# A change to a kernel

A Trainium2 kernel in raw Bass. Each change is traced through the code before it is run; then its result is given, and at the end why.

## The inputs

The reference program's inputs, by name, type and shape:

~~~text
L0_attn_x: float32 [8, 512, 128]
L0_attn_W_qkv: float32 [128, 384]
L0_ffn_gate_weight: float32 [32, 128]
L0_ffn_e_score_correction_bias: float32 [32]
L0_ffn_experts_gate_up: float32 [32, 128, 128]
L0_ffn_experts_down: float32 [32, 128, 64]
L0_ffn_shared_gate_w: float32 [128, 128]
L0_ffn_shared_up_w: float32 [128, 128]
L0_ffn_shared_down_w: float32 [128, 128]
L1_attn_q_w: float32 [128, 128]
L1_attn_q_b: float32 [128]
L1_attn_k_w: float32 [128, 128]
L1_attn_k_b: float32 [128]
L1_attn_v_w: float32 [128, 128]
L1_attn_v_b: float32 [128]
L1_attn_o_w: float32 [128, 128]
L1_attn_o_b: float32 [128]
L1_attn_qn_scale: float32 [128]
L1_attn_kn_scale: float32 [128]
L1_ffn_w_gate: int32 [384, 128]
L1_ffn_w_up: int32 [384, 128]
L1_ffn_w_down: int32 [128, 384]
~~~

## The kernel

This version passes the check below. Parts that the changes do not touch are left out, as marked.

~~~python
from contextlib import ExitStack
import concourse.bass as bass
from concourse import mybir
F32 = mybir.dt.float32
F32R = mybir.dt.float32r
BF16 = mybir.dt.bfloat16
U32 = mybir.dt.uint32
I32 = mybir.dt.int32
ALU = mybir.AluOpType
ACT = mybir.ActivationFunctionType
AX = mybir.AxisListType
P = 128
NB = 8
T = 512
NT = T // P
H = 16
HD = P // H
HG = 4
NG = H // HG
CT = P // HG
PARTS = 3
QKR = PARTS * PARTS * HD
QKP = 96
MXR = QKP + PARTS
# ... lines 25 to 34 left out
HID = 384
NH3 = HID // P
# ... lines 37 to 39 left out
WEIGHT_SCALE = 1.0 / 127.0
S1_N = H * NT
FB = 3
# ... lines 43 to 58 left out
BANK = {t: i % FB for i, t in enumerate(TURNS)}
# ... lines 60 to 83 left out
def layernorm_buffers(ctx, nc, name):
    def sb(n, shape):
        return ctx.enter_context(nc.sbuf_tensor(f"{name}_{n}", shape, F32))
    def sem(n):
        return ctx.enter_context(nc.semaphore(f"{name}_{n}"))
    return {"st": sb("st", [P, NT, 6]), "mv": sb("mv", [P, NT, 2]), "ve": sb("ve", [P, NT]),
            "rstd": sb("rstd", [P, NT]), "gate": sb("gate", [P, 1]),
            "dve": sem("ln_dve"), "pool": sem("ln_pool"), "x_done": sem("x_done")}
# ... lines 92 to 101 left out
def layernorm_apply(nc, dve, g, ln, b, y):
    X = g["X"]
    dve.wait_ge(ln["pool"], 2 * b + 2)
    for k in range(NT):
        ins = nc.vector.tensor_scalar(X[:, b, k, :], y[:, k, :], ln["mv"][:, k, 0:1], ln["rstd"][:, k:k + 1],
                                      ALU.subtract, ALU.mult)
# ... lines 108 to 113 left out
def split_in_parts(eng, ops, src, rest, parts, k, split, parts_done, zero=None):
# ... lines 115 to 120 left out
    ops.tensor_tensor(rest, src, parts[:, 0, :], ALU.subtract).then_inc(split, 1)
# ... lines 122 to 124 left out
    ops.tensor_tensor(parts[:, 2, :], rest, parts[:, 1, :], ALU.subtract).then_inc(parts_done, 1)
# ... lines 126 to 137 left out
def attention0(nc, g, x_t, w_qkv, load_more, more_in):
    X, ident = g["X"], g["ident"]
    scratch = [[nc.dram_tensor(f"parts_{n}{i}", [5, P, T], BF16).ap() for i in range(2)] for n in "qk"]
    with ExitStack() as ctx:
        def sb(name, shape, dt=F32):
            return ctx.enter_context(nc.sbuf_tensor("a0_" + name, shape, dt))
        def sem(name):
            return ctx.enter_context(nc.semaphore("a0_" + name))
        w = sb("w", [P, 3, P])
        xt = [sb(f"xt{i}", [P, T]) for i in range(2)]
# ... lines 148 to 161 left out
        ps_s = ctx.enter_context(nc.psum_tensor("a0_ps_s", [P, 2, UN, T], F32))
        ps_f = ctx.enter_context(nc.psum_tensor("a0_ps_f", [P, FB, T], F32))
        ps_o = ctx.enter_context(nc.psum_tensor("a0_ps_o", [P, T], F32))
        w_in, x_in, xt_in = sem("w_in"), g["x_in"], [sem(f"xt_in{i}") for i in range(2)]
        cleared = sem("cleared")
        q_done, k_done, v_done = sem("q_done"), sem("k_done"), sem("v_done")
        q_taken, k_taken, v_taken = sem("q_taken"), sem("k_taken"), sem("v_taken")
        split, parts_done = sem("split"), sem("parts_done")
        parts_out, fill_in, max_in = sem("parts_out"), sem("fill_in"), sem("max_in")
        stack_in = [sem(f"stack_in{i}") for i in range(NG)]
        s1_done, max_done = sem("s1_done"), sem("max_done")
        mt_done, mt_chain, mt_split, mt_parts = (sem(f"mt_{n}") for n in ("done", "chain", "split", "parts"))
        s2_done, exp_done, pv_done = sem("s2_done"), sem("exp_done"), sem("pv_done")
        o_taken, ot_done, rec_done, att_done, sum_done = (
            sem(n) for n in ("o_taken", "ot_done", "rec_done", "att_done", "sum_done"))
# ... lines 177 to 180 left out
        def _(sp):
            def load_xt(b, p):
                sp.dma_start(xt[p][:, :], x_t[:, bass.ds(b * T, T)]).then_inc(xt_in[p], 16)
# ... lines 184 to 245 left out
        def _(act):
            def take(dst, src, ready, value, done):
                act.wait_ge(ready, value)
                nc.scalar.activation(dst, src, ACT.Copy).then_inc(done, 1)
            def take_v(b, p):
                take(va[p][:, :, :, 0:HD],
                     ps_f[:, BANK["v"], :].rearrange("p (k h d) -> p k h d", k=NT, h=H), v_done, b + 1, v_taken)
            def take_qk(b, n):
                act.wait_ge(parts_done, 2 * b + n - 1 + PARTS_C)
                take(qk[:, n, :], ps_f[:, BANK["qk"[n]], :], (q_done, k_done)[n], b + 1, (q_taken, k_taken)[n])
# ... lines 256 to 284 left out
        def _(pe):
# ... lines 286 to 289 left out
            def turn_max(b, half_no):
                pe.wait_ge(max_done, S1_N * b + HH * NT * (half_no + 1))
                nc.tensor.transpose(ps_f[0:HH * NT, BANK[f"max{half_no}"], 0:P], nmax[:, half_no * HH:(half_no + 1) * HH, :],
                                    ident[:, :]).then_inc(mt_done, 1)
            def v_product(b, p):
                pe.wait_ge(xt_in[p], 8 * (b - p) + 16)
                for kt in range(NT):
                    mm = nc.tensor.matmul(ps_f[:, BANK["v"], kt * P:(kt + 1) * P], xt[p][:, kt * P:(kt + 1) * P],
                                          w[:, 2, :], start=True, stop=True)
                mm.then_inc(v_done, 1)
            def qk_product(b, p, n):
                pe.wait_ge(xt_in[p], 8 * (b - p) + 16)
                nc.tensor.matmul(ps_f[:, BANK["qk"[n]], :], w[:, n, :], xt[p][:, :], start=True,
                                 stop=True).then_inc((q_done, k_done)[n], 1)
            def s1(b, p, n, bank):
# ... lines 305 to 307 left out
                nc.tensor.matmul(ps_f[:, bank, :], qs[p][0:QKP, h, qt * P:(qt + 1) * P], ks[p][0:QKP, h, :],
# ... lines 309 to 353 left out
            def s2(b, p, u):
# ... lines 355 to 358 left out
                for i in range(UN):
                    h = grp * HG + pair * UN + i
                    mm = nc.tensor.matmul(ps_s[:, u % 2, i, :], ks[p][0:MXR, h, kt * P:(kt + 1) * P],
                                          qs[p][0:MXR, h, :], start=True, stop=True)
                mm.then_inc(s2_done, 1)
            def pv(b, p, e):
# ... lines 365 to 370 left out
                for j in range(HG):
                    mm = nc.tensor.matmul(ps_o[j * CT:(j + 1) * CT, :], va[p][:, kt, grp * HG + j, :],
                                          prob[:, (2 * e + j // UN) % PSLOTS, j % UN, :],
                                          start=(kt == 0), stop=(kt == NT - 1))
                mm.then_inc(pv_done, 1)
            def turn_o(b, grp):
                pe.wait_ge(o_taken, NG * b + grp + 1 + O_C)
                for qt in range(NT):
                    mm = nc.tensor.transpose(ps_f[:, BANK[f"o{grp}"], qt * P:(qt + 1) * P],
                                             osb[:, grp % 2, qt * P:(qt + 1) * P], ident[:, :])
                mm.then_inc(ot_done, 1)
# ... lines 382 to 406 left out
        def _(dve):
# ... lines 408 to 412 left out
            def reduce_max(b, n, bank):
                dve.wait_ge(s1_done, S1_N * b + n + 1)
                nc.vector.tensor_reduce(nmax[:, n // NT, n % NT:n % NT + 1], ps_f[:, bank, :], AX.X, ALU.max,
                                        negate=True).then_inc(max_done, 1)
            def split_max(b, half_no):
                k = 2 * b + half_no
                src = ps_f[0:HH * NT, BANK[f"max{half_no}"], 0:P]
# ... lines 420 to 423 left out
                nc.vector.tensor_tensor(mrest[:, :], src, mparts[:, 0, :], ALU.subtract).then_inc(mt_split, 1)
# ... lines 425 to 427 left out
                nc.vector.tensor_tensor(mparts[:, 2, :], mrest[:, :], mparts[:, 1, :],
                                        ALU.subtract).then_inc(mt_parts, 1)
            def divide(b, grp):
                o = ps_f[:, BANK[f"o{grp}"], :].rearrange("p (k j c) -> p k j c", k=NT, c=CT)
# ... lines 432 to 436 left out
                nc.vector.tensor_tensor(dst, o[:, :, :, 0:HD],
                                        rec[:, :, :].unsqueeze(3).broadcast_to([P, NT, HG, HD]),
                                        ALU.mult).then_inc(att_done, 1)
# ... lines 440 to 473 left out
            stats(NB - 1)
            layernorm_apply(nc, dve, g, ln, NB - 1, att)
        @block.gpsimd
        def _(pool):
            pool.sem_inc(parts_done, PARTS_C)
            pool.sem_inc(parts_out, OUT_C)
            def split_qk(b, n):
                pool.wait_ge(parts_out, OUT_C * b + OUT_C)
                pool.wait_ge((q_taken, k_taken)[n], b + 1)
                split_in_parts(pool, nc.gpsimd, qk[:, n, :], rest[:, n, :], parts[:, n, :, :], 2 * b + n, split,
                               parts_done, g["zero"][:, :].broadcast_to([P, T]))
            def units(b, p, u0, u1, qk_on, front, back, tail):
                if u0 == 0 and tail:
                    layernorm_pool(nc, pool, g, ln, b - 1)
                if u1 == NU and qk_on:
                    split_qk(b + 2, 0)
                    split_qk(b + 2, 1)
            walk(pool, units)
            layernorm_pool(nc, pool, g, ln, NB - 1)
def attention1(nc, g, c, xh, xl, ff):
    X, ident = g["X"], g["ident"]
    scratch = [[nc.dram_tensor(f"parts1_{n}{i}", [5, P, T], BF16).ap() for i in range(2)] for n in "qk"]
    with ExitStack() as ctx:
        def sb(name, shape, dt=F32):
            return ctx.enter_context(nc.sbuf_tensor("a1_" + name, shape, dt))
        def sem(name):
# ... lines 500 to 510 stand in the diff
        qk = sb("qk", [P, 2, T])
        rest = sb("rest", [P, T])
        parts = sb("parts", [P, 2, PARTS, T], BF16)
        qs = [sb(f"qs{i}", [P, H, T], BF16) for i in range(2)]
        ks = [sb(f"ks{i}", [P, H, T], BF16) for i in range(2)]
        va = [sb(f"va{i}", [P, NT, H, CT]) for i in range(2)]
        prob = sb("prob", [P, PSLOTS, UN, T])
        osb = sb("osb", [P, 2, T])
        rec = sb("rec", [P, NT, HG])
        att = sb("att", [P, NT, P])
        ln = layernorm_buffers(ctx, nc, "a1")
        ps_s = ctx.enter_context(nc.psum_tensor("a1_ps_s", [P, 2, UN, T], F32))
        ps_f = ctx.enter_context(nc.psum_tensor("a1_ps_f", [P, 2, T], F32))
        ps_o = ctx.enter_context(nc.psum_tensor("a1_ps_o", [P, T], F32))
# ... lines 525 to 530 stand in the diff
        at_done, at_taken, y_done, y_taken = sem("at_done"), sem("at_taken"), sem("y_done"), sem("y_taken")
        xn_done, x_turned, x_hi, x_parted = sem("xn_done"), sem("x_turned"), sem("x_hi"), sem("x_parted")
        s2_done, exp_done, pv_done = sem("s2_done"), sem("exp_done"), sem("pv_done")
        o_taken, ot_done, rec_done, att_done, sum_done = (
            sem(n) for n in ("o_taken", "ot_done", "rec_done", "att_done", "sum_done"))
        S2_C, EXP_C, PV_C, O_C, OT_C, ATT_C = NU, 2, PSLOTS // 2, 1, 2, 1
        PARTS_C, OUT_C = 2, 3 * 16
        FN = 6
        Y_C, R_C, XP_C = 1, 1, 1
        block = ctx.enter_context(nc.Block())
        @block.sync
        def _(sp):
            def parts_to_dram(b, p):
                for n, seg in ((0, 0), (1, 0), (1, 1)):
                    if seg == 0:
                        sp.wait_ge(parts_done, 2 * b + n + 1 + PARTS_C)
                    dst = scratch[n][p].rearrange("r p t -> p r t")
                    if seg == 0:
                        sp.dma_start(dst[:, 0:PARTS, :], parts[:, n, :, :]).then_inc(parts_out, 16)
                    else:
                        sp.dma_start(dst[:, PARTS:5, :], parts[:, n, 0:2, :]).then_inc(parts_out, 16)
            def stack(b, p):
                sp.wait_ge(parts_out, 48 * (b + 1) + OUT_C)
                for grp in range(NG):
                    for n, dst in ((0, qs), (1, ks)):
                        src = scratch[n][p]
                        src = bass.AP(tensor=src.tensor, offset=grp * HG * T,
# ... lines 558 to 571 left out
            for src, ints, _, _ in ff["weights"]:
                sp.dma_start(ints[:, :, :], src).then_inc(ff["in"], 16)
# ... lines 574 to 576 left out
                step(2 * i + 1, 1, True, True)
            step(NB - 2, 0, False, True)
        @block.scalar
        def _(act):
            def take(dst, src, ready, value, done):
                act.wait_ge(ready, value)
                nc.scalar.activation(dst, src, ACT.Copy).then_inc(done, 1)
            def take_o(b, grp):
                act.wait_ge(ot_done, NG * b + grp - 1 + OT_C)
                take(osb[:, grp % 2, :], ps_o[:, :], pv_done, NE * b + NT * (grp + 1) + PV_C, o_taken)
            def units(b, p, u0, u1, qk_on, front, back, tail):
                for u in range(u0, u1):
                    if back:
                        act.wait_ge(s2_done, NU * b + u + 1 + S2_C)
                        if u % 2 == 0:
                            act.wait_ge(pv_done, NE * b + u // 2 - PSLOTS // 2 + 1 + PV_C)
                        nc.scalar.activation(prob[:, u % PSLOTS, :, :], ps_s[:, u % 2, :, :], ACT.Sigmoid,
                                             scale=float(HD) ** -0.5).then_inc(exp_done, 1)
                    if u % 8 == 1 and (back if u > 8 else tail):
                        take_o(*((b, u // 8 - 1) if u > 8 else (b - 1, NG - 1)))
            act.sem_inc(exp_done, EXP_C)
            act.sem_inc(o_taken, O_C)
            walk(act, units, LOOP_U1, True)
            take_o(NB - 1, NG - 1)
        @block.tensor
        def _(pe):
# ... lines 603 to 609 stand in the diff
                    mm = nc.tensor.matmul(ps_f[:, 1, kt * P:(kt + 1) * P], xt[p][:, kt * P:(kt + 1) * P],
                                          w[:, 4, :], start=True, stop=True)
                mm.then_inc(v_done, 1)
            def front_use(b, p, k, v_too):
                if k == 0:
                    pe.wait_ge(x_step, 4 * b + 1)
                elif k == 1:
                    pe.wait_ge(xr_done, b + 1)
                    if v_too:
                        pe.wait_ge(v_taken, b)
                if k >= 2:
                    pe.wait_ge(f_taken, FN * b + max(k - 1, 2))
                if k < 2:
                    src = (xb, xr)[k]
# ... lines 624 to 630 stand in the diff
                if u % (2 * NT) == 0:
                    pe.wait_ge(stack_in[p][grp], 16 * (b - p) + 32)
                pe.wait_ge(exp_done, NU * b + u - 1 + EXP_C)
                for i in range(UN):
                    h = grp * HG + pair * UN + i
                    mm = nc.tensor.matmul(ps_s[:, u % 2, i, :], ks[p][0:QKP, h, kt * P:(kt + 1) * P],
                                          qs[p][0:QKP, h, :], start=True, stop=True)
                mm.then_inc(s2_done, 1)
            def pv(b, p, e):
                grp, kt = e // NT, e % NT
                if e == 0:
                    pe.wait_ge(v_taken, b + 1)
                if kt == 0:
                    pe.wait_ge(o_taken, NG * b + grp + O_C)
                pe.wait_ge(exp_done, NU * b + 2 * e + 2 + EXP_C)
                for j in range(HG):
                    mm = nc.tensor.matmul(ps_o[j * CT:(j + 1) * CT, :], va[p][:, kt, grp * HG + j, :],
                                          prob[:, (2 * e + j // UN) % PSLOTS, j % UN, :],
                                          start=(kt == 0), stop=(kt == NT - 1))
                mm.then_inc(pv_done, 1)
            def turn_o(b, grp):
                pe.wait_ge(o_taken, NG * b + grp + 1 + O_C)
                if grp == 0:
                    pe.wait_ge(y_taken, b + Y_C)
                elif grp == 1:
                    pe.wait_ge(x_parted, b + XP_C)
                else:
                    pe.wait_ge(att_done, NG * b + grp + ATT_C)
                for qt in range(NT):
                    mm = nc.tensor.transpose(ps_t[:, qt, :], osb[:, grp % 2, qt * P:(qt + 1) * P], ident[:, :])
                mm.then_inc(ot_done, 1)
            def turn_all(b):
                pe.wait_ge(att_done, NG * (b + 1) + ATT_C)
                for kt in range(NT):
                    mm = nc.tensor.transpose(ps_t[:, kt, :], att[:, kt, :], ident[:, :])
                mm.then_inc(at_done, 1)
            def project(b):
                pe.wait_ge(at_taken, b + 1)
                for kt in range(NT):
                    mm = nc.tensor.matmul(ps_t[:, kt, :], att_t[:, kt * P:(kt + 1) * P], w[:, 5, :],
                                          start=True, stop=True)
                mm.then_inc(y_done, 1)
            def turn_x_next(b, held):
                pe.wait_ge(xn_done, b + 1)
                pe.wait_ge(att_done, held)
                for kt in range(NT):
                    mm = nc.tensor.transpose(ps_t[:, kt, :], xn[:, kt, :], ident[:, :])
                mm.then_inc(x_turned, 1)
# ... lines 679 to 685 left out
                        s2(b, p, u)
                    if u % 2 == 1 and (back if u > 1 else tail):
                        pv(*((b, p, u // 2 - 1) if u > 1 else (b - 1, 1 - p, NE - 1)))
                    if u % 8 == TURN_AT and (back if u > 8 else tail):
                        turn_o(*((b, u // 8 - 1) if u > 8 else (b - 1, NG - 1)))
                    if u == ALL_AT and tail:
                        turn_all(b - 1)
                    if u == PROJECT_AT and tail:
                        project(b - 1)
                    if u == X_AT and tail:
                        turn_x_next(b - 1, NG * b + 1 + ATT_C)
                    if u in FRONT_AT and qk_on:
                        front_use(b + 2, p, FRONT_AT.index(u), front)
            walk(pe, units, LOOP_U1, True)
            pv(NB - 1, 1, NE - 1)
            turn_o(NB - 1, NG - 1)
            turn_all(NB - 1)
            project(NB - 1)
            pe.wait_ge(y_taken, NB + Y_C)
            turn_x_next(NB - 1, NG * NB + ATT_C)
        @block.vector
        def _(dve):
            dve.sem_inc(y_taken, Y_C)
            dve.sem_inc(x_parted, XP_C)
            dve.sem_inc(rope_done, R_C)
            dve.sem_inc(att_done, ATT_C)
# ... lines 712 to 717 stand in the diff
                dve.wait_ge(x_step, c + 1)
                nc.vector.tensor_tensor(xr[:, :, :], xb[:, :, :], xb[:, :, :], ALU.mult).then_inc(x_step, 1)
                dve.wait_ge(x_step, c + 2)
                nc.vector.tensor_reduce(ms[:, :], xr[:, :, :], AX.X, ALU.add).then_inc(x_step, 1)
                dve.wait_ge(x_step, c + 3)
                nc.vector.tensor_scalar(ms[:, :], ms[:, :], 1.0 / P, RMS_EPS, ALU.mult, ALU.add).then_inc(x_step, 1)
            def scale_x(b):
                dve.wait_ge(x_pow, b + 1)
                nc.vector.tensor_tensor(xr[:, :, :], xb[:, :, :],
# ... lines 727 to 734 stand in the diff
                    dve.wait_ge(parts_done, 2 * b + n - 1 + PARTS_C)
                    dve.wait_ge(rope_done, 2 * b + n + R_C)
                nc.vector.scalar_tensor_tensor(turned[:, k % 2, :], ps_f[:, k % 2, :], bqk[:, k - 2:k - 1],
                                               (cos, sin)[k % 2][:, :], ALU.add, ALU.mult).then_inc(f_taken, 1)
                if k % 2:
                    dve.wait_ge(f_taken, FN * b + k + 1)
                    nc.vector.tensor_tensor(qk[:, n, :], turned[:, 0, :], turned[:, 1, :],
                                            ALU.add).then_inc(rope_done, 1)
            def take_v(b, p):
                if not isinstance(b, int) or b >= 2:
                    dve.wait_ge(pv_done, NE * (b - 1) + PV_C)
                dve.wait_ge(v_done, b + 1)
                nc.vector.tensor_tensor(va[p][:, :, :, 0:HD],
                                        ps_f[:, 1, :].rearrange("p (k h d) -> p k h d", k=NT, h=H),
                                        vb[:, :].rearrange("p (h d) -> p h d", h=H).unsqueeze(1).broadcast_to(
                                            [P, NT, H, HD]), ALU.add).then_inc(v_taken, 1)
            def divide(b, grp):
                o = ps_t[:, :, :].rearrange("p k (j c) -> p k j c", c=CT)
                dve.wait_ge(ot_done, NG * b + grp + 1 + OT_C)
                nc.vector.tensor_scalar_add(rec[:, :, :], o[:, :, :, HD], RENORM_EPS).then_inc(rec_done, 1)
                dve.wait_ge(rec_done, 2 * (NG * b + grp) + 1)
                nc.vector.reciprocal(rec[:, :, :], rec[:, :, :]).then_inc(rec_done, 1)
                dve.wait_ge(rec_done, 2 * (NG * b + grp) + 2)
                dst = att[:, :, grp * HG * HD:(grp + 1) * HG * HD].rearrange("p k (j c) -> p k j c", c=HD)
                nc.vector.tensor_tensor(dst, o[:, :, :, 0:HD],
                                        rec[:, :, :].unsqueeze(3).broadcast_to([P, NT, HG, HD]),
                                        ALU.mult).then_inc(att_done, 1)
            def take_all(b):
                dve.wait_ge(at_done, b + 1)
                nc.vector.tensor_copy(att_t[:, :], ps_t[:, :, :]).then_inc(at_taken, 1)
            def add_x(b):
                dve.wait_ge(y_done, b + 1)
                nc.vector.tensor_tensor(att[:, :, :], ps_t[:, :, :],
                                        ob[:, :].unsqueeze(1).broadcast_to([P, NT, P]), ALU.add).then_inc(y_taken, 1)
                dve.wait_ge(y_taken, b + 1 + Y_C)
                nc.vector.tensor_tensor(att[:, :, :], att[:, :, :], X[:, b, :, :], ALU.add).then_inc(sum_done, 1)
                dve.wait_ge(sum_done, b + 1)
                layernorm_stats(nc, dve, ln, b, att)
            def split_first(n):
                dve.wait_ge(rope_done, n + 1 + R_C)
                split_in_parts(dve, nc.vector, qk[:, n, :], rest[:, :], parts[:, n, :, :], n, split, parts_done)
            def norm(b):
                layernorm_apply(nc, dve, g, ln, b, att)
                dve.wait_ge(ln["x_done"], b + 1)
                nc.vector.memset(ln["gate"][:, :], 0.0)
                nc.vector.tensor_copy(xn[:, :, :], X[:, b, :, :]).then_inc(xn_done, 1)
            def part_x(b):
                src = ps_t[:, :, :].rearrange("p k d -> p (k d)")
                dve.wait_ge(x_turned, b + 1)
                nc.vector.memset(ln["gate"][:, :], 0.0)
                nc.vector.tensor_copy(xh[:, b, :], src).then_inc(x_hi, 1)
                dve.wait_ge(x_hi, b + 1)
                nc.vector.tensor_tensor(xl[:, b, :], src, xh[:, b, :], ALU.subtract).then_inc(x_parted, 1)
            def units(b, p, u0, u1, qk_on, front, back, tail):
                if isinstance(b, int) and b == 0 and u0 == 0:
                    prepare_ffn_weights(nc, dve, ff)
                for u in range(u0, u1):
                    if front and u == V1_AT:
                        take_v(b + 1, 1 - p)
                    if u % 8 == TURN_AT and (back if u > 8 else tail):
                        divide(*((b, u // 8 - 1) if u > 8 else (b - 1, NG - 1)))
                    if u == ALL_AT and tail:
                        take_all(b - 1)
                    if u == PROJECT_AT and tail:
                        add_x(b - 1)
                    if u == NORM1_AT and tail:
                        norm(b - 1)
                    if u == X_AT and tail:
                        part_x(b - 1)
                    if u == RMS_AT and qk_on:
                        rms(b + 2)
                    if u == SCALE_AT and qk_on:
                        scale_x(b + 2)
                    if u in FRONT_AT and qk_on:
                        take_front(b + 2, p, FRONT_AT.index(u))
                        if isinstance(b, int) and b == -2 and u in FRONT_AT[3::2]:
                            split_first(FRONT_AT.index(u) // 2 - 1)
                if isinstance(b, int) and b == -2:
                    dve.wait_ge(cleared, 4)
            walk(dve, units, LOOP_U1, True)
            divide(NB - 1, NG - 1)
            take_all(NB - 1)
            add_x(NB - 1)
            norm(NB - 1)
            part_x(NB - 1)
        @block.gpsimd
        def _(pool):
            pool.sem_inc(parts_done, PARTS_C)
            pool.sem_inc(parts_out, OUT_C)
            def split_qk(b, n):
                pool.wait_ge(parts_out, OUT_C * b + OUT_C)
                pool.wait_ge(rope_done, 2 * b + n + 1 + R_C)
# ... lines 827 to 843 left out
def shared(ctx, nc, x, ident_in, fill):
    def sb(name, shape):
        return ctx.enter_context(nc.sbuf_tensor("g_" + name, shape, F32))
    def sem(name):
        return ctx.enter_context(nc.semaphore(name))
    return {"X": sb("X", [P, NB, NT, P]), "ident": sb("ident", [P, P]), "eps": sb("eps", [P, NT]),
            "neg_half": sb("neg_half", [P, NT]), "zero": sb("zero", [P, 1]), "x": x, "fill": fill, "ident_in": ident_in,
            "x_in": sem("x_in"), "x_out": sem("x_out"), "consts_in": sem("consts_in"), "consts": sem("consts")}
# ... lines 852 to 862 left out
def turn_x_and_route(nc, g, r, ctx, xh, xl, weights, gate):
    X, exp_logits = g["X"], g["exp_logits"]
    xt = ctx.enter_context(nc.sbuf_tensor("moe_xt", [P, NB, T], F32))
    ps = ctx.enter_context(nc.psum_tensor("moe_ps_x", [P, 2, T], F32))
    ps_l0 = ctx.enter_context(nc.psum_tensor("moe_ps_l0", [P, T], F32))
    ps_l = ctx.enter_context(nc.psum_tensor("moe_ps_l", [P, 2 * T // E, E], F32))
    turned, copied, x_hi, w_hi, parted, logits, exp_done = (
        ctx.enter_context(nc.semaphore("moe_" + n))
        for n in ("turned", "copied", "x_hi", "w_hi", "parted", "logits", "exp_done"))
    W_POOL, X_POOL = (1, 2), range(5)
    with nc.Block() as block:
        @block.tensor
        def _(pe):
            for b in range(NB):
                if b >= 2:
                    pe.wait_ge(copied, b - 1)
                for k in range(NT):
                    mm = nc.tensor.transpose(ps[:, b % 2, k * P:(k + 1) * P], X[:, b, k, :], g["ident"][:, :])
                mm.then_inc(turned, 1)
            for b in range(NB):
                pe.wait_ge(copied, b + 1)
                for k in range(NT):
                    dst = ps_l0[:, k * E:(k + 1) * E] if b == 0 else ps_l[:, (b - 1) * NT + k, :]
                    mm = nc.tensor.matmul(dst, xt[:, b, k * P:(k + 1) * P], gate[:, :], start=True, stop=True)
                if b in (0, NB - 1):
                    mm.then_inc(logits, 1)
        @block.scalar
        def _(act):
            def weight_hi(n):
                nc.scalar.activation(weights[n][1][:, :, :], weights[n][0][:, :, :], ACT.Copy).then_inc(w_hi, 1)
            def x_part(b):
                act.wait_ge(copied, b + 1)
                nc.scalar.activation(xh[:, b, :], xt[:, b, :], ACT.Copy).then_inc(x_hi, 1)
# ... lines 896 to 908 left out
        def _(dve):
            nc.vector.tensor_copy(r["identb"][:, :], g["ident"][:, :])
            for b in range(NB):
                dve.wait_ge(turned, b + 1)
                nc.vector.tensor_copy(xt[:, b, :], ps[:, b % 2, :]).then_inc(copied, 1)
            for n, (raw, hi, lo) in enumerate(weights):
                if n not in W_POOL:
                    dve.wait_ge(w_hi, n + 1)
                    nc.vector.tensor_tensor(lo[:, :, :], raw[:, :, :], hi[:, :, :], ALU.subtract).then_inc(parted, 1)
# ... lines 918 to 920 left out
            for b in range(NB):
                if b not in X_POOL:
                    dve.wait_ge(x_hi, b + 1)
                    nc.vector.tensor_tensor(xl[:, b, :], xt[:, b, :], xh[:, b, :], ALU.subtract).then_inc(parted, 1)
        @block.gpsimd
        def _(pool):
            for n in W_POOL:
                raw, hi, lo = weights[n]
                pool.wait_ge(w_hi, n + 1)
                nc.gpsimd.tensor_tensor(lo[:, :, :], raw[:, :, :], hi[:, :, :], ALU.subtract).then_inc(parted, 1)
            for b in X_POOL:
                pool.wait_ge(x_hi, b + 1)
                nc.gpsimd.tensor_tensor(xl[:, b, :], xt[:, b, :], xh[:, b, :], ALU.subtract).then_inc(parted, 1)
def router_buffers(ctx, nc, g):
    def sb(name, shape, dt=F32):
        return ctx.enter_context(nc.sbuf_tensor("r_" + name, shape, dt))
    r = {n: sb(n, shape) for n, shape in (
# ... lines 938 to 947 left out
def route_step(nc, dve, g, r, b, k):
# ... lines 949 to 959 left out
    def hits(n, width):
        shape = [P, NT, n, width]
        return v.tensor_tensor(r["hit"][:, :, 0:n, 0:width], r["topf"][:, :, 0:n].unsqueeze(3).broadcast_to(shape),
                               g["iota"][:, 0:width].unsqueeze(1).unsqueeze(1).broadcast_to(shape), ALU.is_equal)
# ... lines 964 to 989 left out
    elif k == 9:
        ins = v.tensor_tensor(sfc[:, :, :].rearrange(groups, g=NGRP), sfc[:, :, :].rearrange(groups, g=NGRP),
                              r["gmask"][:, :, :].unsqueeze(3).broadcast_to([P, NT, NGRP, E // NGRP]), ALU.mult)
# ... lines 993 to 996 left out
    elif k == 15:
        ins = v.tensor_tensor(score[:, :, :], score[:, :, :], e1[:, :, :], ALU.mult)
# ... lines 999 to 1004 left out
    elif k == 19:
        ins = v.tensor_scalar(den[:, :], den[:, :], ROUTE_SCALE, None, ALU.mult)
    elif k == 20:
        ins = v.tensor_tensor(score[:, :, :], score[:, :, :], den[:, :].unsqueeze(2).broadcast_to([P, NT, E]),
                              ALU.mult)
    elif k == 21:
        ins = v.tensor_copy(cpart[:, :, 0, :], score[:, :, :])
    elif k == 22:
        ins = v.tensor_tensor(e1[:, :, :], score[:, :, :], cpart[:, :, 0, :], ALU.subtract)
    elif k == 23:
        ins = v.tensor_copy(cpart[:, :, 1, :], e1[:, :, :])
    elif k == 24:
        ins = v.tensor_tensor(cpart[:, :, 2, :], e1[:, :, :], cpart[:, :, 1, :], ALU.subtract)
    ins.then_inc(vec, 1)
def feed_forward(nc, g, name, n_un, xh, xl, wg, wu, wd, routed=None, out=None):
    with ExitStack() as ctx:
        def sb(n, shape, dt=F32):
            return ctx.enter_context(nc.sbuf_tensor(f"{name}_{n}", shape, dt))
        def sem(n):
            return ctx.enter_context(nc.semaphore(f"{name}_{n}"))
        X = g["X"]
# ... lines 1026 to 1039 left out
        ps = ctx.enter_context(nc.psum_tensor(f"{name}_ps", [P, 8, T], F32))
# ... lines 1041 to 1046 left out
        g_done, u_done, c_done, silu_done, prod_done, hid_done, hh_done, hl_done, d_done, d_taken = (
            sem(n) for n in ("g_done", "u_done", "c_done", "silu_done", "prod_done", "hid_done", "hh_done",
                             "hl_done", "d_done", "d_taken"))
        t_done, t_taken, ct_turned, ct_taken = (sem(n) for n in ("t_done", "t_taken", "ct_turned", "ct_taken"))
# ... lines 1051 to 1091 left out
        def _(pe):
            pe.sem_inc(d_done, C)
            def product(dst, w, x_parts, j):
                hi, lo = x_parts
                nc.tensor.matmul(dst, w[0][:, j, :], hi, start=True, stop=False)
                nc.tensor.matmul(dst, w[1][:, j, :], hi, start=False, stop=False)
                return nc.tensor.matmul(dst, w[0][:, j, :], lo, start=False, stop=True)
# ... lines 1099 to 1122 left out
            def turn(b):
# ... lines 1124 to 1127 left out
                for q in range(NT):
                    mm = nc.tensor.transpose(ps_t[:, q * P:(q + 1) * P], dsb[:, q * P:(q + 1) * P], g["ident"][:, :])
                mm.then_inc(t_done, 1)
            def turn_ct(b):
# ... lines 1132 to 1134 left out
                for k in range(NT):
                    mm = nc.tensor.transpose(ps_ct[:, k * P:(k + 1) * P], r["cpart"][:, k, :, :], r["identb"][:, :])
                mm.then_inc(ct_turned, 1)
# ... lines 1138 to 1174 left out
        def _(dve):
# ... lines 1176 to 1179 left out
            def unit(b, j):
# ... lines 1181 to 1184 left out
                if j < n_c:
                    nc.vector.tensor_tensor(prod[:, bank(j), :], *src, ALU.mult).then_inc(prod_done, 1)
# ... lines 1187 to 1189 left out
                    nc.vector.tensor_tensor(dst, prod[:, bank(j), :], ps_c[:, j % 2, :],
                                            ALU.mult).then_inc(hid_done, 1)
                else:
                    dve.wait_ge(hl_done, n - since(j, hid_at) + 1 + C)
                    nc.vector.tensor_tensor(dst, *src, ALU.mult).then_inc(prod_done, 1)
# ... lines 1195 to 1208 left out
                    dve.wait_ge(t_done, e + 1)
                    nc.vector.tensor_tensor(y[:, :, :], ps_t.rearrange("p (k d) -> p k d", k=NT), X[:, e, :, :],
                                            ALU.add).then_inc(t_taken, 1)
                if end_of(b, j, 1) is not None:
                    dve.wait_ge(t_taken, end_of(b, j, 1) + 1 + C)
                    layernorm_stats(nc, dve, ln, end_of(b, j, 1), y)
                if routes(b):
                    if j < len(STEPS_BEHIND):
                        for k in range(STEPS_BEHIND[j - 1] if j else 0, STEPS_BEHIND[j]):
                            route_step(nc, dve, g, r, b + 1, k)
                    if j == CT_COPY:
                        copy_ct(b + 1)
            if routed:
                copy_ct(0)
            walk(dve, step)
        @block.gpsimd
        def _(pool):
            pool.sem_inc(hl_done, C)
            def hidden_lo(b, j):
                n = n_un * b + j
                pool.wait_ge(hh_done, n + 1 + C)
                nc.gpsimd.tensor_tensor(hl[:, part_at(j), :], hid[:, hid_at(j), :], hh[:, part_at(j), :],
                                        ALU.subtract).then_inc(hl_done, 1)
            def step(b, j):
                if at(b, j, 1) is not None:
                    hidden_lo(*at(b, j, 1))
                if end_of(b, j, 2) is not None:
                    layernorm_pool(nc, pool, g, ln, end_of(b, j, 2))
            walk(pool, step)
def prepare_ffn_weights(nc, dve, ff):
    done, w, n = ff["done"], ff["w"], 0
    dve.wait_ge(ff["in"], 16 * len(ff["weights"]))
    for _, ints, hi, lo in ff["weights"]:
        nc.vector.tensor_copy(w[:, :, :], ints[:, :, :]).then_inc(done, 1)
        dve.wait_ge(done, n + 1)
        nc.vector.tensor_scalar(w[:, :, :], w[:, :, :], WEIGHT_SCALE, None, ALU.mult).then_inc(done, 1)
        dve.wait_ge(done, n + 2)
        nc.vector.tensor_copy(hi[:, :, :], w[:, :, :]).then_inc(done, 1)
        dve.wait_ge(done, n + 3)
        nc.vector.tensor_tensor(lo[:, :, :], w[:, :, :], hi[:, :, :], ALU.subtract).then_inc(done, 1)
        n += 4
        dve.wait_ge(done, n)
def program(nc, ident, fill, iota, sel, x, x_t, w_qkv, gate_t, bias, wg, wu, wd, w1, b1, v_b, o_b, qn, kn, cos, sin,
            fg, fu, fd, out):
    with ExitStack() as ctx:
        g = shared(ctx, nc, x, ident, fill)
        c1 = {n: ctx.enter_context(nc.sbuf_tensor("a1_" + n, shape, F32)) for n, shape in ATT1_SHAPES.items()}
        c1_in = ctx.enter_context(nc.semaphore("a1_in"))
        setup(nc, g)
        with ExitStack() as part:
            def sb(name, shape, dt=F32, ctx=part):
                return ctx.enter_context(nc.sbuf_tensor(name, shape, dt))
            raw = [sb(f"moe_w{n}", [P, FF, P]) for n in "gud"]
            sel_sb = sb("moe_sel", [PARTS * E, NPAIR, P], BF16)
            gate_sb = sb("router_gate", [P, E])
            g["bias"], g["iota"] = sb("moe_bias", [P, E]), sb("moe_iota", [P, E])
            moe_in = part.enter_context(nc.semaphore("moe_in"))
            def load_moe(sp):
                for dst, src in zip(raw + [sel_sb], (wg, wu, wd, sel)):
                    sp.dma_start(dst[:, :, :], src).then_inc(moe_in, 16)
                sp.dma_start(gate_sb[:, :], gate_t).then_inc(moe_in, 16)
                for dst, src in ((g["bias"], bias), (g["iota"], iota)):
                    sp.dma_start(dst[:, :], bass.AP(tensor=src.tensor, offset=0,
                                                    ap=[[0, P], [1, E]])).then_inc(moe_in, 16)
            def load_attention1(sp):
                for dst, src in ((c1["w"][:, :, :], w1), (c1["bqk"][:, :], b1), (c1["cos"][:, :], cos),
                                 (c1["sin"][:, :], sin), (c1["norm_scale"][:, 0:1], qn),
                                 (c1["norm_scale"][:, 1:2], kn),
                                 (c1["vb"][:, :], bass.AP(tensor=v_b.tensor, offset=0, ap=[[0, P], [1, P]])),
                                 (c1["ob"][:, :], bass.AP(tensor=o_b.tensor, offset=0, ap=[[0, P], [1, P]]))):
                    sp.dma_start(dst, src).then_inc(c1_in, 16)
            def load_more(sp):
                load_moe(sp)
                load_attention1(sp)
            def all_in(sp):
                sp.wait_ge(moe_in, 7 * 16)
                sp.wait_ge(c1_in, 8 * 16)
            attention0(nc, g, x_t, w_qkv, load_more, all_in)
            weights = [(w, sb(f"moe_hi{n}", [P, FF, P], F32R), sb(f"moe_lo{n}", [P, FF, P], F32R))
                       for n, w in enumerate(raw)]
            xh, xl = sb("moe_xh", [P, NB, T], F32R), sb("moe_xl", [P, NB, T], F32R)
            g["exp_logits"] = sb("moe_exp", [P, NB * NT, E])
            r = router_buffers(part, nc, g)
            with ExitStack() as turning:
                turn_x_and_route(nc, g, r, turning, xh, xl, weights, gate_sb)
            feed_forward(nc, g, "moe", FF, xh, xl, *(w[1:] for w in weights),
                         routed=(r, sel_sb))
        with ExitStack() as part:
            def sb(name, shape, dt=F32):
                return part.enter_context(nc.sbuf_tensor(name, shape, dt))
            shape = [P, NH3, P]
            ff = {"in": part.enter_context(nc.semaphore("ff_in")), "done": part.enter_context(nc.semaphore("ff_done")),
                  "w": sb("ff_w", shape),
                  "weights": [(src, sb("ff_i" + n, shape, I32), sb("ff_whi" + n, shape, F32R),
                               sb("ff_wlo" + n, shape, F32R)) for n, src in (("g", fg), ("u", fu), ("d", fd))]}
            xh, xl = sb("ff_xh", [P, NB, T], F32R), sb("ff_xl", [P, NB, T], F32R)
            attention1(nc, g, c1, xh, xl, ff)
            feed_forward(nc, g, "ff", NH3, xh, xl, *(w[2:] for w in ff["weights"]), out=out)
def layouts(i):
    import numpy as np
    r = {}
    r["ident"] = np.eye(P, dtype=np.float32)
    r["fill"] = np.stack([np.zeros(H * T), np.ones(H * T)]).astype("bfloat16")
    r["iota"] = np.arange(E, dtype=np.float32)
    sel = np.zeros((PARTS, E, NPAIR, P), np.float32)
    for j in range(NPAIR):
        sel[:, 2 * j, j, :EI] = 1
        sel[:, 2 * j + 1, j, EI:] = 1
    r["sel"] = sel.reshape(PARTS * E, NPAIR, P).astype("bfloat16")
    x = np.asarray(i["L0_attn_x"])
    r["x"] = x
    r["x_t"] = np.ascontiguousarray(x.reshape(NB * T, P).T)
    dims, heads = np.divmod(np.arange(P), H)
    order = heads * HD + dims
    turned = heads * HD + (dims ^ 1)
    w = np.asarray(i["L0_attn_W_qkv"])
    r["w_qkv"] = np.ascontiguousarray(np.concatenate([w[:, :P][:, order], w[:, P:2 * P][:, order], w[:, 2 * P:]], 1))
    r["gate_t"] = np.ascontiguousarray(np.asarray(i["L0_ffn_gate_weight"]).T)
    r["bias"] = np.asarray(i["L0_ffn_e_score_correction_bias"])
    gu = np.asarray(i["L0_ffn_experts_gate_up"])
    for n, (a, shared_w) in {"wg": (gu[:, :EI], i["L0_ffn_shared_gate_w"]),
                             "wu": (gu[:, EI:], i["L0_ffn_shared_up_w"])}.items():
# ... lines 1331 to 1336 left out
    r["w1"] = np.ascontiguousarray(np.stack([q[:, order], q[:, turned], k[:, order], k[:, turned], v, o], 1))
    qb, kb = np.asarray(i["L1_attn_q_b"]), np.asarray(i["L1_attn_k_b"])
    r["b1"] = np.ascontiguousarray(np.stack([qb[order], qb[turned], kb[order], kb[turned]], 1))
# ... lines 1340 to 1346 left out
    for n, a in (("fg", "gate"), ("fu", "up")):
        r[n] = np.ascontiguousarray(np.asarray(i["L1_ffn_w_" + a]).T.reshape(P, NH3, P))
    r["fd"] = np.ascontiguousarray(np.asarray(i["L1_ffn_w_down"]).T.reshape(NH3, P, P).transpose(1, 0, 2))
    return r
def kernel(**inputs):
# ... lines 1352 to 1356 left out
    for name, a in layouts(inputs).items():
        arrays[f"in_{name}"] = a
        args.append(nc.dram_tensor(f"in_{name}", a.shape, _mybir.dt.from_np(a.dtype), kind="ExternalInput").ap())
# ... lines 1360 to 1363 left out
~~~

## The check

Each version is built for the chip and then run in the instruction-level simulator with its race detector on. The run must end, and the outputs must be finite and agree with the reference within bounds. A version can fail by a data race, a semaphore race, a deadlock, NaN or inf, wrong values, a read of memory that it has not written, or a refusal by the build. The simulator fills memory that was never written with NaN and refuses most reads of bytes that still belong to an earlier tile.

## Change 1, to the kernel above

~~~diff
--- before.py
+++ after.py
@@ -500,11 +500,12 @@
             return ctx.enter_context(nc.semaphore("a1_" + name))
         w, bqk, norm_scale, vb, ob, cos, sin = (c[n] for n in ATT1_SHAPES)
         xb = sb("xb", [P, NT, P])
-        xn = sb("xn", [P, NT, P])
+        xn = xb
         xr = sb("xr", [P, NT, P])
         ms = sb("ms", [P, NT])
         rr = sb("rr", [P, NT])
-        xrt = sb("xrt", [P, T])
+        xrh, xrl = sb("xrh", [P, T], F32R), sb("xrl", [P, T], F32R)
+        wh, wl = sb("wh", [P, 4, P], F32R), sb("wl", [P, 4, P], F32R)
         turned = sb("turned", [P, 2, T])
         att_t = sb("att_t", [P, T])
         xt = [sb(f"xt{i}", [P, T]) for i in range(2)]
@@ -525,6 +526,7 @@
         ps_t = ctx.enter_context(nc.psum_tensor("a1_ps_t", [P, NT, P], F32))
         fill_in, w_scaled, cleared = sem("fill_in"), sem("w_scaled"), sem("cleared")
         x_step, x_pow, xr_done = sem("x_step"), sem("x_pow"), sem("xr_done")
+        xrh_done = sem("xrh_done")
         f_done, f_taken, rope_step, rope_done = sem("f_done"), sem("f_taken"), sem("rope_step"), sem("rope_done")
         v_done, v_taken, split, parts_done = sem("v_done"), sem("v_taken"), sem("split"), sem("parts_done")
         parts_out, stack_in = sem("parts_out"), [[sem(f"stack_in{i}{j}") for j in range(NG)] for i in range(2)]
@@ -603,7 +605,7 @@
             pe.sem_inc(s2_done, S2_C)
             pe.sem_inc(pv_done, PV_C)
             pe.sem_inc(ot_done, OT_C)
-            pe.wait_ge(w_scaled, 2)
+            pe.wait_ge(w_scaled, 4)
             def v_product(b, p):
                 pe.wait_ge(f_taken, FN * (b + 1))
                 for kt in range(NT):
@@ -624,7 +626,10 @@
                     for kt in range(NT):
                         mm = nc.tensor.transpose(ps_f[:, k, kt * P:(kt + 1) * P], src[:, kt, :], g["ident"][:, :])
                 else:
-                    mm = nc.tensor.matmul(ps_f[:, k % 2, :], w[:, k - 2, :], xrt[:, :], start=True, stop=True)
+                    dst = ps_f[:, k % 2, :]
+                    nc.tensor.matmul(dst, wh[:, k - 2, :], xrh[:, :], start=True, stop=False)
+                    nc.tensor.matmul(dst, wl[:, k - 2, :], xrh[:, :], start=False, stop=False)
+                    mm = nc.tensor.matmul(dst, wh[:, k - 2, :], xrl[:, :], start=False, stop=True)
                 mm.then_inc(f_done, 1)
             def s2(b, p, u):
                 grp, kt, pair = u // (2 * NT), u // 2 % NT, u % 2
@@ -712,6 +717,10 @@
             for n in range(2):
                 nc.vector.tensor_scalar(w[:, 2 * n:2 * n + 2, :], w[:, 2 * n:2 * n + 2, :], norm_scale[:, n:n + 1],
                                         None, ALU.mult).then_inc(w_scaled, 1)
+            dve.wait_ge(w_scaled, 2)
+            nc.vector.tensor_copy(wh[:, :, :], w[:, 0:4, :]).then_inc(w_scaled, 1)
+            dve.wait_ge(w_scaled, 3)
+            nc.vector.tensor_tensor(wl[:, :, :], w[:, 0:4, :], wh[:, :, :], ALU.subtract).then_inc(w_scaled, 1)
             def rms(b):
                 c = 4 * b
                 nc.vector.tensor_copy(xb[:, :, :], X[:, b, :, :]).then_inc(x_step, 1)
@@ -727,8 +736,13 @@
                                         rr[:, :].unsqueeze(2).broadcast_to([P, NT, P]), ALU.mult).then_inc(xr_done, 1)
             def take_front(b, p, k):
                 dve.wait_ge(f_done, FN * b + k + 1)
-                if k < 2:
-                    nc.vector.tensor_copy((xt[p], xrt)[k][:, :], ps_f[:, k, :]).then_inc(f_taken, 1)
+                if k == 0:
+                    nc.vector.tensor_copy(xt[p][:, :], ps_f[:, k, :]).then_inc(f_taken, 1)
+                    return
+                if k == 1:
+                    nc.vector.tensor_copy(xrh[:, :], ps_f[:, k, :]).then_inc(xrh_done, 1)
+                    dve.wait_ge(xrh_done, b + 1)
+                    nc.vector.tensor_tensor(xrl[:, :], ps_f[:, k, :], xrh[:, :], ALU.subtract).then_inc(f_taken, 1)
                     return
                 n = (k - 2) // 2
                 if k % 2 == 0:
~~~

### Trace

1. Hunks in order.
 - Buffers: `xn = xb` drops a [P, NT, P] F32 buffer. `xrt` goes, `xrh`/`xrl` [P, T] F32R and `wh`/`wl` [P, 4, P] F32R come.
 - Semaphore `xrh_done` is added.
 - PE: `pe.wait_ge(w_scaled, 2)` becomes 4.
 - PE `front_use`, k = 2..5: one F32 matmul becomes three F32R matmuls into bank `k % 2` of `ps_f`.
 - DVE prologue: two ops fill `wh` and `wl`, each with an increment of `w_scaled`.
 - DVE `take_front`: k = 0 still copies to `xt[p]`. k = 1 writes `xrh`, waits, then writes `xrl` from bank 1.

2. Space. Growth is 2·2048 (`xrh`, `xrl`) + 2·2048 (`wh`, `wl`) − 2048 (`xn`) − 2048 (`xrt`) = +4096 bytes per partition. Is there room in attention1?
 - Shared: X 16384, ident 512, eps 16, neg_half 16, zero 4: 16932.
 - c1, with shapes inferred from the loads and uses: w 3072, bqk 16, cos and sin 4096, norm_scale 8, vb and ob 1024: 8216, running 25148.
 - ff: w 1536 and nine buffers of 1536: 15360, running 40508. xh and xl 32768: 73276.
 - a1 after the change: xb 2048, xr 2048, ms and rr 32, xrh/xrl 4096, wh/wl 4096, turned 4096, att_t 2048, xt 4096: 22560. Then qk 4096, rest 2048, parts 6144, qs and ks 65536, va 16384: 116768.
 - `prob` is PSLOTS·UN·2048. The PSUM of attention1 holds 2·UN + 2 + 1 + 1 banks, so UN is at most 2, and `j // UN` over four heads with `j % UN` slots fits UN = 2. PSLOTS = 6 would have put the passing version at 208704 + 8192 = 216896, above the limit, so an even PSLOTS is at most 4: 16384, running 133152.
 - osb 4096, rec 64, att 2048, ln 96 + 32 + 16 + 16 + 4 = 164: 139524.
 Total 73276 + 139524 = 212800.

3. The Trainium skill's SBUF page gives 224 KiB less 16 KiB of descriptor scratch, about 208 KiB, or 212992 bytes. Slack is 192 bytes. If each small buffer were rounded to 32 bytes, the additions are 16 + 16 + 28 (eps, neg_half, zero), 16 + 24 (bqk, norm_scale), 16 + 16 (ms, rr), 16 + 16 + 28 (ve, rstd, gate) = 192, and the sum is exactly 212992. That still fits if nothing else is resident. Without the `xn = xb` alias it would be 2048 over. Any further small reservation by the builder is not visible, so this place stays a risk but not a finding.

4. `wh`, `wl`. The two `tensor_scalar` ops raise `w_scaled` to 2. `dve.wait_ge(w_scaled, 2)` precedes the copy to `wh` (3), and `dve.wait_ge(w_scaled, 3)` precedes the subtraction (4). The Vector engine page of the Trainium skill says the DRAIN does not protect a same-engine read after write; these waits do. PE waits for 4, so both parts exist before its first use. Slices `w[:, 4, :]` and `w[:, 5, :]` stay F32 and unscaled. Index k − 2 runs 0..3, inside the four slices.

5. `xrh`, `xrl`, first trip b = 0. `dve.wait_ge(f_done, 2)`, then the copy raises `xrh_done` to 1, `wait_ge(xrh_done, 1)` passes, and the subtraction raises `f_taken` to 2. PE for k = 2 waits for `FN * b + max(k - 1, 2)` = 2. The increment comes from the later op, and the earlier one was waited for, so both parts are visible. For b = 3 the waits are f_done 20, xrh_done 4, f_taken 20. For b = 7: f_done 44, xrh_done 8, f_taken 44. One `f_taken` increment per k remains, so every FN count holds.

6. Can the new `xrh` write meet matmuls of the previous batch? DVE's `take_front` for k = 5 waited for `f_done` = FN·(b−1) + 6, which the last of the three matmuls raises. MATMULs complete in program order, so all readers of both parts are finished.

7. Bank 1 is now read twice at k = 1. Its next PE writer is k = 3, which waits for `f_taken` FN·b + 2, raised by the second read. `v_product` waits for FN·(b+1), later still. Bank 0 at k = 2 was released by k = 0, below the same threshold. No PE write overlaps a DVE read.

8. Accumulation: start True, False, False with the three instructions adjacent on PE, and the same 128×512 output in one 2 KiB bank. No other group enters the bank between them, so bits cleared by the first are set for the next two. The omitted product is low × low. The same scheme and the same F32R operand types stand in `product` of `feed_forward`. The engine reading is legal: one PSUM input (`ps_f`), one SBUF input, output in SBUF, and the rounding copy writes F32R.

9. The alias. `norm(b-1)` now writes `xb`, `rms(b+2)` also writes it, and PE reads it in front k = 0 and in `turn_x_next`. Can norm overwrite a batch that the front still needs? It can only if norm falls between rms and front k = 0 or scale_x. The constants NORM1_AT, X_AT, RMS_AT, SCALE_AT and FRONT_AT are left out. The printed waits place X_AT: `turn_x_next` needs att_done NG·b + 1 + ATT_C, from divide(b, 0) at u = 8 + TURN_AT, and turn_o(b, 1) at 16 + TURN_AT needs x_parted. The DVE branches are written in the order norm, part_x, rms, scale_x, take_front, which does not by itself fix the units.

10. With norm and part_x before rms in a pass: norm's copy raises `xn_done`, PE transposes, `part_x` waits `x_turned` b + 1, and only then does DVE issue the rms copy. PE's read of the alias is thereby complete. In the other direction, DVE passed `f_done` for front k = 0 before the next norm, so PE's read of `xb` is complete; scale_x's read is complete too, since front k = 1 waits for `xr_done` on PE and DVE waits for its `f_done`. Both write directions close.

11. Ends of the loop. At b = −2, rms(0) and rms(1) have no tail, so xb carries only batch data. After the walk, norm(7) writes `xb`; part_x(6) waited for x_turned and the last front ended long before. PE then waits for xn_done 8 before `turn_x_next(7)`. No new wait crosses engines, so no new cycle appears; `xrh_done` is raised by the op directly ahead of its wait.

12. Weighing. The split path is ordered and legal. The two open places are a space sum at the edge, which fits on the printed buffers, and the unit positions behind the alias. The riskiest new access is the rms copy over the shared `xb`, closed by `dve.wait_ge(x_turned, b + 1)` in `part_x` under the source-order placement. The forecast is that the version passes; a refusal for space is the likeliest alternative.

Verdict before the run: it passes the check (chance of passing: 64 in 100).

### Result

The version was refused by the build.

~~~text
AssertionError: ran out of SBUF while allocating tensor a1_st (dt.float32[128, 4, 6]); need 96B, have 64B (base=229280, top=229344)
  line 1319, in program: attention1(nc, g, c1, xh, xl, ff)
  line 522, in attention1: ln = layernorm_buffers(ctx, nc, "a1")
  line 89, in layernorm_buffers: return {"st": sb("st", [P, NT, 6]), "mv": sb("mv", [P, NT, 2]), "ve": sb("ve", [P, NT]),
  line 86, in sb: return ctx.enter_context(nc.sbuf_tensor(f"{name}_{n}", shape, F32))
~~~

## Trying a fix

The build stops at `a1_st`: 4·6·4 = 96 bytes per partition are needed, and 229344 − 229280 = 64 remain. `layernorm_buffers` then still wants 32 + 16 + 16 + 4 = 68, so the full shortage is 100 bytes, or 160 if small buffers round up to 32. Step 3 of the trace put this sum at the edge and let it fit. The `xrh`/`xrl` and `wh`/`wl` lines add 8192 bytes; dropping `xn` and `xrt` returns only 4096. A repair must supply at least 160 bytes while keeping the split. `ff_w`, 1536 bytes, is only scratch for `prepare_ffn_weights`, which the Vector engine runs at `b == 0`, before its first `divide` writes `att`. Lending `att` to it needs no semaphore and leaves the new operands alone.

~~~diff
--- before.py
+++ after.py
@@ -802,5 +802,5 @@
             def units(b, p, u0, u1, qk_on, front, back, tail):
                 if isinstance(b, int) and b == 0 and u0 == 0:
-                    prepare_ffn_weights(nc, dve, ff)
+                    prepare_ffn_weights(nc, dve, dict(ff, w=att[:, 0:NH3, :]))
                 for u in range(u0, u1):
                     if front and u == V1_AT:
@@ -1313,5 +1313,4 @@
             shape = [P, NH3, P]
             ff = {"in": part.enter_context(nc.semaphore("ff_in")), "done": part.enter_context(nc.semaphore("ff_done")),
-                  "w": sb("ff_w", shape),
                   "weights": [(src, sb("ff_i" + n, shape, I32), sb("ff_whi" + n, shape, F32R),
                                sb("ff_wlo" + n, shape, F32R)) for n, src in (("g", fg), ("u", fu), ("d", fd))]}
~~~

Removing `ff_w` moves the base down to 227744, and even 224 rounded bytes of layernorm buffers end at 227968, below 229344. `NH3` is 3, so the slice fits the four blocks of `att`. The final `dve.wait_ge(done, n)` orders the scratch accesses before the first `divide`. A left-out use of `ff["w"]` is unlikely. The main remaining risk is the `xn = xb` alias, whose unit positions are not printed and which the refusal hid. Chance of passing: 77 in 100.

The patched version passed the check.

The patch cures the fault for the check: the build now finds room, and the run, in the simulator and not on a chip, ends with accepted results. It removes storage, adds no wait and gives up no part of the change. That `ff["w"]` has no other use, and that the scratch runs before the first `divide`, rested on left-out lines such as `walk`. The alias `xn = xb` was not tested alone.

## Why change 1 failed

The rule comes from the message: every SBUF buffer live at one time must end at or below the top that the allocator reports. Buffers of the enclosing scope count too: `ff_w` is allocated in `program` before `attention1` and stays live through it.

Before the change, on 32-byte rounding, 3936 bytes were free after `attention1`'s allocations. That margin, not any order of events, protected these lines.

On a chip. The build refuses this version, so no program exists and nothing reaches a chip.

The trace in hindsight. Step 3 went wrong. It took 212992 bytes as wholly available, reached "exactly 212992" with 32-byte rounding, and concluded "That still fits if nothing else is resident", although that is zero slack. The Trainium skill's SBUF page gives only about 208 KiB as usable, which does not support a pass by zero bytes.

The message shows the top 32 bytes below 224 KiB (229376). If 16384 bytes of scratch lie at the bottom, 212960 remain, so step 3's own rounded total is already 32 over.

Its buffers before `st` round to 212768, while 229280 − 16384 is 212896. The other 128 bytes have no printed owner. Step 2's additions hold on recount, and its inferred sizes agree to within those 128 bytes.

Step 12 then carried this over as "fits on the printed buffers" and ranked the pass above a refusal that the trace's own sum had left without margin. The alias `xn = xb`, over which it saw the riskiest new access, stays in the patched version, which passes. Step 11 also has a slip without effect on the verdict: with `rms(b + 2)`, b = −2 runs only rms(0), and rms(1) belongs to b = −1.

To carry over. When the rounded SBUF total comes out within a few hundred bytes below the approximate 208 KiB limit, do not count on a fit, because bytes without a printed owner can use up that margin; they did here. Count buffers of the enclosing scope, such as `ff_w`, that stay live.
